# A change to a kernel

A Trainium2 kernel in raw Bass. Each change is traced through the code before it is run; then its result is given, and at the end why.

## The inputs

From the reference program:

~~~python
kernel_name = 'mk_conv_preact_d4_conv_nchw32_r4_824ed0'
~~~

The reference program's inputs, by name, type and shape:

~~~text
x: float32 [16, 32, 64, 64]
L0_conv_weights_r: float32 [4, 32, 32, 8, 16]
L0_conv_weights_i: float32 [4, 32, 32, 8, 16]
L1_conv_gain: float32 [1, 6]
L2_conv_weight: float32 [32, 32, 5, 5]
L3_conv_weights: float32 [32, 32, 64, 64]
~~~

## The kernel

This version passes the check below. Parts that the changes do not touch are left out, as marked.

~~~python
from contextlib import ExitStack
import numpy as np
import concourse.bass as bass
from concourse import mybir
F32 = mybir.dt.float32
F16 = mybir.dt.float16
I32 = mybir.dt.int32
ALU = mybir.AluOpType
ACT = mybir.ActivationFunctionType
AX = mybir.AxisListType
B, C, N = 16, 32, 64
P = 128
Q = B * C // P
IB = P // C
PIX = N * N
CH = 512
NCH = PIX // CH
ROWS = CH // N
SLOT = N // 2
KT = 16
# ... lines 21 to 25 left out
KX = sum(len(b) for b in L0_BLOCKS)
SLOT_AT = [[8 * (f // 2) + 2 * k + f % 2 for k in range(4)] for f in range(SLOT // 4)]
PS = 8
# ... lines 29 to 34 left out
START = 32
# ... lines 36 to 45 left out
    fw = np.stack([np.cos(ang * np.outer(n, kt)), -np.sin(ang * np.outer(n, kt))], 1)
# ... lines 47 to 55 left out
    fw = np.stack([np.cos(ang * np.outer(n, s)), -np.sin(ang * np.outer(n, s))], 1)
# ... lines 57 to 64 left out
    f0 = np.zeros((N, 2, N, 2))
# ... lines 66 to 80 left out
    th = 2 * np.pi / PS * (np.outer(y, y) + np.outer(x, x))
# ... lines 82 to 109 left out
        high = out[k].astype(np.float16)
# ... lines 111 to 118 left out
    th = 2 * np.pi / N * np.outer(a, b)
# ... lines 120 to 122 left out
class Program:
    def __init__(self, nc, ctx, ins, out):
        self.nc, self.ins, self.out, self.names = nc, ins, out, set()
        self.ctx = ctx
        self.X = self.sb(ctx, "X", [P, Q, PIX])
        self.ident = self.sb(ctx, "ident", [P, P])
# ... lines 129 to 135 left out
        self.rstd = self.sb(ctx, "rstd", [P, Q])
        self.shift = self.sb(ctx, "shift", [P, Q])
        self.eps = self.sb(ctx, "eps", [P, 2])
        self.banks = ctx.enter_context(nc.psum_tensor("bank", [P, 8, CH], F32))
        self.psum = [self.banks[:, i] for i in range(8)]
# ... lines 141 to 145 left out
    def sb(self, ctx, name, shape, dt=F32):
        return ctx.enter_context(self.nc.sbuf_tensor(name, shape, dt))
    def sem(self, name):
        assert name not in self.names
        self.names.add(name)
        return self.ctx.enter_context(self.nc.semaphore(name))
    def keep_warm(self, pe, n):
        for _ in range(n):
# ... lines 154 to 158 left out
        at = (NCH + 2) * q
# ... lines 160 to 168 left out
        summed, read, deviation, done = (self.sem(f"{name}_{x}") for x in ("sum", "var", "dev", "norm"))
# ... lines 170 to 173 left out
            def _(sp):
                for t, n in loads:
                    sp.dma_start(t[:], self.ins[n]).then_inc(const, 16)
                for to, of in copies:
                    sp.dma_start(to, of).then_inc(const, 16)
                if loads or copies:
                    sp.wait_ge(const, 16 * (len(loads) + len(copies)))
            @block.tensor
            def _(pe):
                pe.matmul(sm[:, 0:2 * Q], self.pair[:], self.st[:].rearrange("p q t -> p (q t)"),
                          start=True, stop=True).then_inc(summed, 1)
            @block.scalar
            def _(act):
                act.wait_ge(read, 4)
                act.activation(self.sd[:], self.var[:], ACT.Sqrt, bias=self.eps[:, 0:1]).then_inc(deviation, 1)
# ... lines 189 to 202 left out
    def normalise(self, act, dst, q, c, ready, patches=False):
        to, of = dst[:, c * CH:(c + 1) * CH], self.X[:, q, c * CH:(c + 1) * CH]
        if patches:
            to = to.rearrange("p (a y x) -> p a y x", a=PS, x=PS)
            of = of.rearrange("p (y a x) -> p a y x", y=PS, x=PS)
        act.activation(to, of, ACT.Identity,
                       scale=self.rstd[:, bass.ds(q, 1)], bias=self.shift[:, bass.ds(q, 1)]).then_inc(ready, 1)
def kernel_spectra_stage(pr, loads, filt):
    nc, ps = pr.nc, pr.psum
# ... lines 212 to 215 left out
    turned, rows_read = pr.sem("ks_turned"), pr.sem("ks_rows_read")
    made, made_read = pr.sem("ks_made"), pr.sem("ks_made_read")
    stored, step, eps = pr.kf_stored, pr.sem("ks_step"), pr.sem("ks_eps")
    x_groups = pr.ins["x"].rearrange("(q b) c h w -> q (b c) (h w)", b=IB)
    with ExitStack() as ctx:
        spec = [pr.sb(ctx, f"ks_spec{p}", [P, QUADS, 2, IB, N]) for p in range(2)]
        src = [pr.sb(ctx, f"ks_src{p}", [P, C // 2, 2, P]) for p in range(2)]
        rows = [pr.sb(ctx, f"ks_rows{p}", [P, 2, 2 * SLOT, C]) for p in range(2)]
        fw = pr.sb(ctx, "ks_fw", [P, N])
        fh, fh0 = (pr.sb(ctx, f"ks_{n}", [P, 2, P]) for n in ("fh", "fh0"))
        with nc.Block() as block:
            @block.sync
            def _(sp):
# ... lines 229 to 238 left out
                with sp.Fori(0, Q - 1) as i:
                    sp.dma_start(pr.X[:, i, :], x_groups[i]).then_inc(x_loaded, 16)
                    for p in range(2):
                        sp.wait_ge(turned, START + 8 * i + 4 * p + 4)
                        load(2 * i + p + 2, p)
                sp.dma_start(pr.X[:, Q - 1, :], x_groups[Q - 1]).then_inc(x_loaded, 16)
# ... lines 245 to 249 left out
            def _(pe):
                def transform_rows(n, p, m, nth):
                    for g in range(2):
                        if m == 0:
                            pe.wait_ge(loaded[p][g], 16 * nth + 16)
                        pe.wait_ge(rows_read, START + 8 * n + 4 * m + 2 * g - 2)
# ... lines 256 to 260 left out
                        last.then_inc(turned, 1)
                def transform_columns(n, p, u):
                    if u == 0:
                        pe.wait_ge(rows_read, START + 8 * n + 8)
                    pe.wait_ge(made_read, START + 4 * n + u - 1)
                    banks = [ps[4 + 2 * (u % 2) + j] for j in range(2)]
                    def product(f, m, j, part, slots, mats):
                        half, at = slice(j * N, (j + 1) * N), SLOT * part + 4 * f
                        to = (f % 2 * 2 + m) * P
                        return pe.matmul(banks[j][0:slots * C, to:to + P],
                                         rows[p][half, m, at:at + slots].rearrange("p s c -> p (s c)"), mats[half, part],
                                         start=part == 0, stop=part == 1)
# ... lines 273 to 278 left out
                    last.then_inc(made, 1)
# ... lines 280 to 286 left out
                pe.sem_inc(turned, START)
                pe.sem_inc(made, START)
# ... lines 289 to 299 left out
            def _(dve):
# ... lines 301 to 303 left out
                dve.sem_inc(rows_read, START)
                with dve.Fori(0, tiles // 2) as i:
                    for p in range(2):
                        n = 2 * i + p
                        for m in range(2):
# ... lines 309 to 313 left out
                            if m == 0:
                                dve.wait_ge(made, START + 4 * n - 4)
                            for g in range(2):
                                dve.wait_ge(turned, START + 4 * n + 2 * m + g + 1)
                                for r in range(2):
                                    dve.tensor_copy(rows[p][:, m, :, C // 2 * g + r:C // 2 * (g + 1):2],
                                                    ps[2 * g + r][:].rearrange("p (c n) -> p n c", n=N)
                                                    ).then_inc(rows_read, 1)
# ... lines 322 to 324 left out
            def _(act):
                act.sem_inc(made_read, START)
                for p in range(2):
                    act.sem_inc(stored[p], START)
                with act.Fori(0, tiles // 2) as i:
                    for p in range(2):
                        n = 2 * i + p
                        act.wait_ge(stored[p], START + 32 * i)
                        for u in range(4):
                            act.wait_ge(made, START + 4 * n + u + 1)
                            for j in range(2):
                                c = act.copy(spec[p][:, 2 * u:2 * u + 2, :, j:IB:2].rearrange("p f t m k -> p f m t k"),
                                             ps[4 + 2 * (u % 2) + j][:].rearrange("p (f m t k) -> p f m t k", f=2, m=2, t=2))
                            c.then_inc(made_read, 1)
                        act.wait_ge(made_read, START + 4 * n + 4)
                        for part in range(2):
# ... lines 341 to 511 stand in the diff
        with nc.Block() as block:
            @block.sync
            def _(sp):
                for p in range(2):
                    sp.wait_ge(pr.kf_stored[p], START + 16 * (C // IB))
                for w in range(4):
                    for part, n in enumerate(("L0_conv_weights_r", "L0_conv_weights_i")):
                        to = (w % 2 * 2 + part) * C
                        sp.dma_start(wb[to:to + C, w // 2].rearrange("p o x y -> p (o x y)"),
                                     pr.ins[n][w].rearrange("i o x y -> i (o x y)")).then_inc(w_loaded, 16)
                for q in range(Q - 1):
                    sp.wait_ge(negated, S * q + S)
                    for part in range(2):
                        for k in range(4):
                            sp.dma_start(pr.xf[q, part, :, S * k:S * k + S].rearrange("c k n -> c (k n)"),
                                         xm[q % 2][k * C:(k + 1) * C, part].rearrange("p s k r b -> p (s k r b)")
                                         ).then_inc(moved[q % 2], 16)
                    sp.wait_ge(moved[q % 2], 128 * (q // 2) + 128)
                    for w in range(4):
                        for part in range(2):
                            to = (w % 2 * 2 + part) * C
                            n = len(L0_BLOCKS[w])
                            sp.dma_start(xb[to:to + C, w // 2, q, :, 0:n].rearrange("c k x r b -> c k (x r b)"),
# ... lines 535 to 537 left out
            def _(pe):
                filt.spread_largest(pe)
                fwd.products(pe)
            def last_group(eng, copy, blocks):
                eng.wait_ge(negated, S * Q)
                for w in blocks:
                    n = len(L0_BLOCKS[w])
                    for part in range(2):
                        to = (w % 2 * 2 + part) * C
                        for k in range(4):
                            copy(xb[to:to + C, w // 2, Q - 1, S * k:S * k + S, 0:n].rearrange(
                                "c s x r b -> c s (x r b)"),
                                xm[(Q - 1) % 2][k * C:(k + 1) * C, part, :, L0_OFF[w]:L0_OFF[w] + n].rearrange(
# ... lines 551 to 566 stand in the diff
                filt.find_power(dve)
                fwd.low_parts(dve)
# ... lines 569 to 580 stand in the diff
    used = [len(b) for b in L0_BLOCKS]
    PAIR = 4 * K2
    seq = pr.sem("m0_seq")
    with ExitStack() as ctx:
        scaled = pr.sb(ctx, "c2_scaled", [P, C, KS * KS])
        parts = [pr.sb(ctx, f"c2_part{i}", [P, C, KS * KS], F16) for i in range(2)]
        with nc.Block() as block:
            @block.tensor
            def _(pe):
                pe.wait_ge(w_loaded, 16 * 8)
                pe.wait_ge(xb_loaded, 16 * 8 * (Q - 1))
                for t in range(KT // 4):
                    for n in range(PAIR):
                        for w in range(4):
# ... lines 595 to 598 left out
                            at = slice(w % 2 * 2 * C, (w % 2 + 1) * 2 * C)
# ... lines 600 to 604 left out
            def copy_out(copy, t, bank):
                for kt in (2 * bank, 2 * bank + 1):
                    for w in range(4):
                        copy(y[kt % 4 * C:(kt % 4 + 1) * C, t, L0_OFF[w]:L0_OFF[w] + used[w]].rearrange(
                            "p x r b -> p (x r b)"),
                            ps[bank][w * C:(w + 1) * C, kt % 2 * CH // 2:kt % 2 * CH // 2 + used[w] * 2 * B])
            @block.vector
            def _(dve):
                filt.lay_out(dve, scaled, parts, seq)
                for p in range(2):
                    dve.wait_ge(pr.kf_stored[p], START + 16 * (C // IB))
                for t in range(KT // 4):
                    dve.wait_ge(mixed, t + 1)
                    copy_out(dve.tensor_copy, t, 2 * t)
            @block.scalar
            def _(act):
                for p in range(2):
                    act.wait_ge(pr.kf_stored[p], START + 16 * (C // IB))
                for t in range(KT // 4):
                    act.wait_ge(mixed, t + 1)
                    copy_out(act.copy, t, 2 * t + 1)
            @block.gpsimd
            def _(pool):
                for p in range(2):
                    pool.wait_ge(pr.kf_stored[p], START + 16 * (C // IB))
                pool.memset(y[:, :, KX:].rearrange("p s x r b -> p s (x r b)"), 0.0)
def inverse_stage(pr, name, y, slots, modes, mats, rows4, loads, copies):
    nc, ps = pr.nc, pr.psum
# ... lines 633 to 635 left out
    AHEAD = 3
    per = CH // (rows4 * N)
    staged, turned, turned_read = (pr.sem(f"{name}_{n}") for n in ("staged", "turned", "turned_read"))
    made, made_read, turned2, turned2_read = (pr.sem(f"{name}_{n}") for n in
                                              ("made", "made_read", "turned2", "turned2_read"))
    pixels, added, step, next_const = (pr.sem(f"{name}_{n}") for n in ("pixels", "added", "step", "next_const"))
    padded = pr.sem(f"{name}_padded")
    with ExitStack() as ctx:
        yq = pr.sb(ctx, f"{name}_yq", [P, SG, modes, 2, IB])
        cols = pr.sb(ctx, f"{name}_cols", [P, slots, IB, C])
        rows = pr.sb(ctx, f"{name}_rows", [P, N, slots, 2])
        tt = [pr.sb(ctx, f"{name}_tt{p}", [P, CH]) for p in range(4)]
        mh, mh0, mw = mats
        with nc.Block() as block:
            @block.sync
            def _(sp):
                for t, n in loads:
                    sp.dma_start(t[:], pr.ins[n]).then_inc(next_const, 16)
                for to, of in copies:
                    sp.dma_start(to, of).then_inc(next_const, 16)
                sp.wait_ge(next_const, 16 * (len(loads) + len(copies)))
# ... lines 657 to 661 left out
            def _(pool):
                if K < P:
                    pool.memset(cols[K:P], 0.0).then_inc(padded, 1)
                else:
                    pool.sem_inc(padded, 1)
                with pool.Fori(1, Q) as q:
                    pool.wait_ge(turned, START + SG * q)
                    for s in range(SG):
                        stage(pool, q, s)
            @block.tensor
            def _(pe):
                pe.sem_inc(turned, START)
                with pe.Fori(0, Q) as q:
                    def turn(s):
                        pe.wait_ge(staged, SG * q + s + 1)
                        if s >= 4:
                            pe.wait_ge(turned_read, SG * q + s - 3)
                        pe.sem_inc(pr.pace, 1)
                        for b in range(IB):
                            m = pe.transpose(ps[s % 4][0:K, b * P:(b + 1) * P],
                                             yq[:, s].rearrange("p k r b -> p (k r) b")[:, :, b], pr.ident[:])
                        m.then_inc(turned, 1)
# ... lines 684 to 686 left out
                    for s in range(SG):
                        if s + AHEAD < SG:
                            turn(s + AHEAD)
                        pe.wait_ge(turned_read, SG * q + s + 1)
# ... lines 691 to 762 left out
    nc, ps = pr.nc, pr.psum
    SG = SLOT // 4
    turned, first, first_read, made, pixels, added, stored = (pr.sem(f"i3_{n}") for n in (
        "turned", "first", "first_read", "made", "pixels", "added", "stored"))
    turned_read, made_read = ([pr.sem(f"i3_{n}{e}") for e in range(2)] for n in ("turned_read", "made_read"))
# ... lines 768 to 780 left out
            def _(sp):
                for c in range(NCH):
                    for q in range(Q):
                        sp.wait_ge(added, Q * c + q + 1)
                        at = slice(c * CH, (c + 1) * CH)
                        sp.dma_start(out_groups[q][:, at], pr.X[:, q, at]).then_inc(stored, 16)
                sp.wait_ge(stored, 16 * NCH * Q)
            @block.tensor
            def _(pe):
                def turn(b):
                    for a in range(SG * b, SG * b + SG):
                        q, half = a % SG // 2, a % 2
                        if a >= 4:
                            wait_read(pe, turned_read, turned_by, a - 3)
                        for s in range(4):
                            m = pe.transpose(ps[a % 4][:, s * P:(s + 1) * P],
                                             xm[:, 4 * half + s, :, :, IB * q + b].rearrange("p k r -> p (k r)"),
                                             pr.ident[:])
                        m.then_inc(turned, 1)
# ... lines 800 to 866 left out
            def _(act):
                for a in range(SLOT):
                    copy_turned(act, act.copy, 1, a)
                for k in range(SLOT):
                    copy_made(act, act.copy, 1, k)
def l1_edge_stage(pr, means, tables, edge, mm):
    nc, ps = pr.nc, pr.psum
# ... lines 874 to 876 left out
    gained, mask, mats = (pr.sem(f"e1_{n}") for n in ("gained", "mask", "mats"))
# ... lines 878 to 894 left out
            def _(sp):
                sp.dma_start(gain[:], pr.ins["L1_conv_gain"].rearrange("a n -> n a")).then_inc(gained, 16)
            @block.scalar
            def _(act):
                act.wait_ge(seq, 10)
                act.activation(g1[:], g2[:], ACT.Sqrt, bias=sq_eps[:, 0:1]).then_inc(root, 1)
# ... lines 901 to 994 left out
    nc, ps = pr.nc, pr.psum
    ready, turned = pr.sem("p1_ready"), pr.sem("p1_turned")
    turned_read, filtered, added, scaled = (pr.sem(f"p1_{n}") for n in ("turned_read", "filtered", "added", "scaled"))
    finished, step = pr.sem("p1_finished"), pr.sem("p1_step")
    with ExitStack() as ctx:
        src = pr.sb(ctx, "p1_src", [P, PIX])
# ... lines 1001 to 1008 left out
                    def turn(j):
                        pe.wait_ge(ready, NCH * q + j + 1)
                        if j >= 2:
                            pe.wait_ge(turned_read, NCH * q + j - 1)
                        for k in range(4):
                            m = pe.transpose(ps[j % 2][:, k * P:(k + 1) * P],
                                             src[:, (4 * j + k) * P:(4 * j + k + 1) * P], pr.ident[:])
                        m.then_inc(turned, 1)
# ... lines 1017 to 1067 left out
            def _(pool):
                with pool.Fori(0, Q) as q:
                    for j in range(NCH):
                        pool.wait_ge(scaled, NCH * q + j + 1)
                        pool.wait_ge(added, START + NCH * q + j + 1)
                        x = pr.X[:, q, j * CH:(j + 1) * CH].rearrange("p (y a x) -> p a y x", y=PS, x=PS)
                        pool.tensor_tensor(x, x, tmp[j % 2][:].rearrange("p a (y x) -> p a y x", x=PS),
                                           ALU.add).then_inc(finished, 1)
class Filter5:
    def __init__(self, pr, ctx):
        self.pr = pr
        self.raw = pr.sb(ctx, "c2_raw", [P, C, KS * KS])
        self.high, self.low = (pr.sb(ctx, f"c2_{n}", [P, 3, 3, 4, C], F16) for n in ("w_high", "w_low"))
# ... lines 1081 to 1102 left out
    def spread_largest(self, pe):
        bank = self.pr.psum[7]
# ... lines 1105 to 1108 left out
    def find_power(self, dve):
        bank, power = self.pr.psum[7], self.power
# ... lines 1111 to 1134 left out
        for to, of in zip((self.high, self.low), parts):
# ... lines 1136 to 1140 left out
def l2_stage(pr, filt):
    nc, ps = pr.nc, pr.psum
    ready, padded, high, low = ([pr.sem(f"c2_{n}{b}") for b in range(IB)] for n in ("ready", "padded", "high", "low"))
# ... lines 1144 to 1147 left out
    with ExitStack() as ctx:
# ... lines 1149 to 1151 left out
        with nc.Block() as block:
# ... lines 1153 to 1159 left out
            def pad(eng, copy, q, b):
# ... lines 1161 to 1167 left out
                eng.wait_ge(padded[b], PADS * q + 6)
                first, second = R[0:2 * C, b], R[2 * C:P, b]
                even, odd = (first, second) if b % 2 == 0 else (second, first)
                copy(even[:, 0:HP:HP - 1, :], even[:, 1:HP - 2:HP - 4, :]).then_inc(padded[b], 1)
                copy(odd[:, HP - 2, :], odd[:, HP - 3, :]).then_inc(padded[b], 1)
                copy(odd[:, HP - 1, :], odd[:, 1, :]).then_inc(padded[b], 1)
            def low_part(eng, q, b):
                eng.wait_ge(high[b], q + 1)
                eng.tensor_tensor(rl[:, q, b].rearrange("p k w -> p (k w)"), R[:, b].rearrange("p k w -> p (k w)"),
                                  rh[:, q, b].rearrange("p k w -> p (k w)"), ALU.subtract).then_inc(low[b], 1)
            @block.scalar
            def _(act):
                act.wait_ge(scales, 1)
                def group(q, pads):
                    def normalise(b):
                        at = slice(b * C, (b + 1) * C)
                        act.wait_ge(low[b], START + q)
                        for p in range(4 if pads else 2):
                            to, of = parity(q, b, p)
                            act.activation(to, of, ACT.Identity, scale=nrm[at, 0, bass.ds(q, 1)],
                                           bias=nrm[at, 1, bass.ds(q, 1)]).then_inc(ready[b], 1)
# ... lines 1189 to 1191 left out
                    for b in range(IB):
# ... lines 1193 to 1199 left out
                        act.copy(rh[:, q, b].rearrange("p k w -> p (k w)"), R[:, b].rearrange("p k w -> p (k w)")
                                 ).then_inc(high[b], 1)
# ... lines 1202 to 1205 left out
            def _(pool):
                for b in range(IB):
                    pool.sem_inc(low[b], START)
                with pool.Fori(1, Q) as q:
                    for b in range(IB):
                        low_part(pool, q, b)
            @block.tensor
            def _(pe):
                pr.keep_warm(pe, 26)
                for q in range(Q):
                    for n in range(TILES // 2):
# ... lines 1217 to 1219 left out
                        def product(odd, oy, ky, kx, t, rows, start, stop):
                            b = 2 * pair + odd
                            w = ((filt.high, filt.high, filt.low), (filt.high_odd, filt.high_odd, filt.low_odd))[odd][t]
                            d = (rh, rl, rh)[t]
                            y, x = HALF * half + 2 - ky, 2 - kx
                            return pe.matmul(ps[2 * n + (oy + odd) % 2][2 * oy * C:2 * (oy + 1) * C, :],
                                             w[rows, ky, kx, 2 * oy:2 * oy + 2].rearrange("p o c -> p (o c)"),
                                             d[rows, q, b, y:y + HALF, x:x + HN], start=start, stop=stop)
# ... lines 1228 to 1234 left out
                        for i, (kx, t) in enumerate(terms):
                            for odd in range(2):
                                for oy in range(2):
                                    first = 2 * C * ((oy + odd) % 2)
                                    m = product(odd, oy, 2 * oy, kx, t, slice(first, first + 2 * C), False,
# ... lines 1240 to 1242 left out
            def _(dve):
                dve.sem_inc(added, START)
                dve.tensor_scalar(nrm[:, 0, :], pr.rstd[:], X_UP, None, ALU.mult)
                dve.tensor_scalar(nrm[:, 1, :], pr.shift[:], X_UP, None, ALU.mult).then_inc(scales, 1)
                dve.wait_ge(scales, 1)
                for b in range(IB):
                    at = slice(b * C, (b + 1) * C)
                    for p in range(2, 4):
                        to, of = parity(0, b, p)
                        dve.tensor_scalar(to, of, nrm[at, 0, 0:1], nrm[at, 1, 0:1], ALU.mult, ALU.add
                                          ).then_inc(ready[b], 1)
                    pad(dve, dve.tensor_copy, 0, b)
                    low_part(dve, 0, b)
                with dve.Fori(0, Q) as q:
                    for n in range(TILES // 2):
# ... lines 1258 to 1264 left out
                        for odd, oy, ox in np.ndindex(2, 2, 2):
                            b = 2 * (n % 2) + odd
                            at = slice(b * C, (b + 1) * C)
                            o = 2 * oy + ox
                            x = pr.X[at, q, :].rearrange("p (y r x s) -> p y r x s", r=2, x=HN, s=2)[
                                :, HALF * half:HALF * half + HALF, oy, :, ox]
                            of = ps[2 * n + (oy + odd) % 2][o * C:(o + 1) * C, :]
                            dve.scalar_tensor_tensor(x, of.rearrange("p (y x) -> p y x", x=HN),
                                                     filt.power[at, 2:3], x, ALU.mult, ALU.add).then_inc(added, 1)
                    dve.wait_ge(added, START + 32 * q + 32)
                    for c in range(NCH // 2, NCH):
                        pr.chunk_stats(dve, q, c, step)
# ... lines 1277 to 1283 stand in the diff
                load_kernel_spectra(sp, pr, kf0, 0, 0, loaded0)
            @block.tensor
            def _(pe):
                fwd.products(pe)
            @block.vector
            def _(dve):
# ... lines 1290 to 1298 stand in the diff
            at = (2 * s2 + part) * C
            sp.dma_start(to[at:at + C].rearrange("c j o k -> c j (o k)"),
                         pr.kf[2 * i + s2, pair * 2 * C:(pair + 1) * 2 * C, part].rearrange(
                             "(j c) t n -> c j (t n)", j=2)).then_inc(loaded, 16)
def l3_mix_stage(pr, xm, kf0, loaded):
    nc, ps = pr.nc, pr.psum
    PAIRS = SLOT // 8
    UNITS = 4
    H = N // 2
    staged, copied, mixed, mixed_read, fix, zeroed = (pr.sem(f"m3_{n}") for n in (
        "staged", "copied", "mixed", "mixed_read", "fix", "zeroed"))
    with ExitStack() as ctx:
        kf = [kf0, pr.sb(ctx, "m3_kf1", [P, 2, C, N])]
        xp = [pr.sb(ctx, f"m3_xp{p}", [P, 2, H, 2, 2 * B]) for p in range(2)]
        def spectrum(i, l, j, s2):
            at = (2 * (l // 2) + j) * C
            return xm[at:at + C, 2 * i + s2, H * (l % 2):H * (l % 2) + H]
# ... lines 1316 to 1319 left out
        def clear(eng, half):
            eng.memset(xp[half][0:2 * C, :, :, 1], 0.0)
            return eng.memset(xp[half][2 * C:P, :, :, 0], 0.0)
        with nc.Block() as block:
            @block.sync
            def _(sp):
                load_kernel_spectra(sp, pr, kf[1], 0, 1, loaded[1])
                with sp.Fori(1, PAIRS) as i:
                    for p in range(2):
                        sp.wait_ge(mixed, START + UNITS * i + 2 * p - 2)
                        load_kernel_spectra(sp, pr, kf[p], i, p, loaded[p])
            @block.gpsimd
            def _(pool):
                clear(pool, 0).then_inc(zeroed, 1)
            @block.vector
            def _(dve):
                def stage(i, l):
                    for j in range(2):
                        dve.tensor_copy(real(l, j, 0), spectrum(i, l, j, 0).rearrange("p k r b -> p k (r b)"))
                        for s2 in range(2):
                            of, to = spectrum(i, l, j, s2), imaginary(l, j, s2)
# ... lines 1341 to 1361 left out
            def _(pe):
                pe.sem_inc(mixed, START)
                pr.keep_warm(pe, 16)
                pe.wait_ge(zeroed, 2)
                with pe.Fori(0, PAIRS) as i:
                    for l in range(UNITS):
# ... lines 1368 to 1373 left out
                        pe.sem_inc(pr.pace, 1)
# ... lines 1375 to 1383 left out
            def _(act):
                act.sem_inc(mixed_read, START)
# ... lines 1386 to 1413 left out
def matrices(pr, ctx, shapes, dt=F32):
    tiles = [pr.sb(ctx, f"c_{n}", shape, dt) for n, shape in shapes]
    return tiles, [(t, n) for t, (n, _) in zip(tiles, shapes)]
def four_layers(nc, ins, out, stop=None):
    with ExitStack() as ctx:
        pr = Program(nc, ctx, ins, out)
# ... lines 1420 to 1422 left out
        with ExitStack() as first:
            filt = Filter5(pr, first)
            with ExitStack() as layer:
                fwd, fwd_loads = matrices(pr, layer, [("l0_fw", [P, 2, 4 * KT]), ("l0_fh", [P, 2, 2 * KX])], F16)
# ... lines 1427 to 1453 left out
        with ExitStack() as layer:
            xm = pr.sb(layer, "xm", [P, SLOT // 4, N, 2, B])
# ... lines 1456 to 1466 left out
        def _(sp):
            og = pr.out.rearrange("(q b) c h w -> q (b c) (h w)", b=IB)
            for q in range(Q):
                sp.dma_start(og[q], pr.X[:, q, :]).then_inc(s, 16)
            sp.wait_ge(s, 64)
_INS = ["x", "L0_conv_weights_r", "L0_conv_weights_i", "L1_conv_gain", "L2_conv_weight", "L3_conv_weights"]
def kernel(**inputs):
# ... lines 1474 to 1478 left out
    ins = {n: nc.dram_tensor(f"in_{n}", a.shape, F16 if a.dtype == np.float16 else F32, kind="ExternalInput").ap()
# ... lines 1480 to 1484 left out
~~~

## The check

Each version is built for the chip and then run in the instruction-level simulator with its race detector on. The run must end, and the outputs must be finite and agree with the reference within bounds. A version can fail by a data race, a semaphore race, a deadlock, NaN or inf, wrong values, a read of memory that it has not written, or a refusal by the build. The simulator fills memory that was never written with NaN and refuses most reads of bytes that still belong to an earlier tile.

## Change 1, to the kernel above

~~~diff
--- before.py
+++ after.py
@@ -341,171 +341,164 @@
                             act.dma_start(pr.kf[:, :, part, n, :].rearrange("s p n -> p s n"),
                                           spec[p][:, :, part].rearrange("p s o k -> p s (o k)")).then_inc(stored[p], 16)
 class Forward:
-    def __init__(self, pr, ctx, name, mats, slot_at, rows_by_act, norm_by_act, norm_by_dve):
+    AHEAD = 3
+    RING = 4
+    def __init__(self, pr, ctx, name, mats, slot_at, rows_by_act, normal_by):
         self.pr, self.slot_at = pr, slot_at
-        self.norm_by_act, self.norm_by_dve = norm_by_act, norm_by_dve
-        self.by = [1 if j % 2 and rows_by_act else 0 for j in range(NCH)]
+        self.S = len(slot_at)
+        self.RW = 2 * 2 * 4 * self.S
         self.fw, self.fh, self.fh0 = mats
+        per = NCH // self.S
+        place = {(0, q, j): 2 * (NCH * q + j) for q in range(Q) for j in range(NCH)}
+        place |= {(1, q, s): 2 * (NCH * q + NCH + per * s + 2) + 1 for q in range(Q) for s in range(self.S)}
+        self.units = sorted(place, key=place.get)
+        self.at = {u: n for n, u in enumerate(self.units)}
+        self.rows_by = ["act" if j in rows_by_act else "dve" for j in range(NCH)]
+        self.normal_by = normal_by
         self.turned, self.turned_read, self.high, self.made, self.kept = (
             pr.sem(f"{name}_{n}") for n in ("turned", "turned_read", "high", "made", "kept"))
-        self.ready = [pr.sem(f"{name}_ready{c}") for c in range(NCH)]
-        self.rows_read = [pr.sem(f"{name}_rows_read{e}") for e in range(2)]
-        self.S = len(slot_at)
-        self.G = NCH + self.S
-        self.RW = 2 * 2 * 4 * self.S
-        self.src = pr.sb(ctx, f"{name}_src", [P, PIX])
-        self.th, self.tl = ([pr.sb(ctx, f"{name}_{n}{p}", [P, CH], F16) for p in range(4)] for n in ("th", "tl"))
-        self.rows = pr.sb(ctx, f"{name}_rows", [P, N, 2, 4 * self.S])
-        self.ch, self.cl = (pr.sb(ctx, f"{name}_{n}", [P, IB, 4 * self.S, C], F16) for n in ("ch", "cl"))
-    def wait_rows(self, pe, q, j):
-        for e in range(2):
-            n = self.by[:j + 1].count(e)
-            if n:
-                pe.wait_ge(self.rows_read[e], self.by.count(e) * q + n)
+        self.ready = {e: pr.sem(f"{name}_ready_{e}") for e in ("act", "dve", "pool")}
+        self.rows_read = {e: pr.sem(f"{name}_rows_read_{e}") for e in ("act", "dve")}
+        self.src = pr.sb(ctx, f"{name}_src", [P, self.RING, CH])
+        self.th, self.tl = (pr.sb(ctx, f"{name}_{n}", [P, self.RING, CH], F16) for n in ("th", "tl"))
+        self.rows = [pr.sb(ctx, f"{name}_rows{p}", [P, N, 2, 4 * self.S]) for p in range(2)]
+    def normal_count(self, e, q, j):
+        return sum(self.normal_by(*divmod(m, NCH)) == e for m in range(NCH * q + j + 1))
+    def rows_count(self, e, q, j):
+        return self.rows_by.count(e) * q + self.rows_by[:j + 1].count(e)
+    def wait_evicted(self, eng, n):
+        kind, q, i = self.units[n]
+        if kind:
+            eng.wait_ge(self.kept, self.S * q + i + 1)
+        else:
+            e = self.rows_by[i]
+            eng.wait_ge(self.rows_read[e], self.rows_count(e, q, i))
+    def wait_source_free(self, eng, q, j):
+        m = NCH * q + j - self.RING
+        if m >= 0:
+            eng.wait_ge(self.turned, self.at[0, m // NCH, m % NCH] + 1)
     def products(self, pe):
-        ps, S, G, RW = self.pr.psum, self.S, self.G, self.RW
-        AHEAD = 3
+        ps, width = self.pr.psum, self.fh.shape[-1]
         def product(to, h, l, m):
             pe.matmul(to, h, m[:, 0], start=True, stop=False)
             pe.matmul(to, h, m[:, 1], start=False, stop=False)
             return pe.matmul(to, l, m[:, 0], start=False, stop=True)
-        pe.sem_inc(self.turned, START)
+        def turn(n):
+            kind, q, i = self.units[n]
+            if n >= self.RING:
+                pe.wait_ge(self.turned_read, n - self.RING + 1)
+            if kind == 0:
+                e = self.normal_by(q, i)
+                pe.wait_ge(self.ready[e], self.normal_count(e, q, i))
+                for k in range(4):
+                    m = pe.transpose(ps[n % 4][:, k * P:(k + 1) * P],
+                                     self.src[:, (NCH * q + i) % self.RING, k * P:(k + 1) * P], self.pr.ident[:])
+            else:
+                if i == 0:
+                    for e in ("act", "dve"):
+                        if e in self.rows_by:
+                            pe.wait_ge(self.rows_read[e], self.rows_count(e, q, NCH - 1))
+                for k in range(4):
+                    m = pe.transpose(ps[n % 4][:, k * P:(k + 1) * P],
+                                     self.rows[q % 2][:, :, :, self.slot_at[i][k]].rearrange("p h r -> p (h r)"),
+                                     self.pr.ident[:])
+            m.then_inc(self.turned, 1)
+        def multiply(n):
+            kind, q, i = self.units[n]
+            pe.wait_ge(self.turned_read, n + 1)
+            if n >= 4:
+                self.wait_evicted(pe, n - 4)
+            bank, th, tl = ps[4 + n % 4], self.th[:, n % self.RING], self.tl[:, n % self.RING]
+            for k in range(4):
+                at = slice(k * P, (k + 1) * P)
+                w = width if kind else self.RW
+                m = product(bank[:, k * w:(k + 1) * w], th[:, at], tl[:, at], self.fh if kind else self.fw)
+            if kind and i == 0 and self.fh0 is not None:
+                for b in range(IB):
+                    at = slice(b * P, b * P + C)
+                    m = product(bank[0:C, b * width:(b + 1) * width], th[:, at], tl[:, at], self.fh0)
+            m.then_inc(self.made, 1)
         self.pr.keep_warm(pe, 7)
-        with pe.Fori(0, Q) as q:
-            def turn(j):
-                pe.wait_ge(self.ready[j], q + 1)
-                if j >= 4:
-                    pe.wait_ge(self.turned_read, G * q + j - 3)
-                for k in range(4):
-                    at = (4 * j + k) * P
-                    m = pe.transpose(ps[j % 4][:, k * P:(k + 1) * P], self.src[:, at:at + P], self.pr.ident[:])
-                m.then_inc(self.turned, 1)
-            for j in range(AHEAD):
-                turn(j)
-            for j in range(NCH):
-                if j + AHEAD < NCH:
-                    turn(j + AHEAD)
-                pe.wait_ge(self.turned_read, G * q + j + 1)
-                if j < 4:
-                    pe.wait_ge(self.kept, START + S * q + j - 3)
-                else:
-                    self.wait_rows(pe, q, j - 4)
-                for k in range(4):
-                    at = slice(k * P, (k + 1) * P)
-                    m = product(ps[4 + j % 4][:, k * RW:(k + 1) * RW], self.th[j % 4][:, at], self.tl[j % 4][:, at],
-                                self.fw)
-                m.then_inc(self.made, 1)
-            self.wait_rows(pe, q, NCH - 1)
-            def turn_columns(s):
-                if s >= 4:
-                    pe.wait_ge(self.turned_read, G * q + NCH + s - 3)
-                for k in range(4):
-                    m = pe.transpose(ps[s % 4][:, k * P:(k + 1) * P],
-                                     self.rows[:, :, :, self.slot_at[s][k]].rearrange("p h r -> p (h r)"),
-                                     self.pr.ident[:])
-                m.then_inc(self.turned, 1)
-            for s in range(AHEAD):
-                turn_columns(s)
-            for s in range(S):
-                if s + AHEAD < S:
-                    turn_columns(s + AHEAD)
-                pe.wait_ge(self.turned_read, G * q + NCH + s + 1)
-                if s >= 4:
-                    pe.wait_ge(self.kept, START + S * q + s - 3)
-                width = self.fh.shape[-1]
-                for b in range(IB):
-                    at = slice(4 * s, 4 * s + 4)
-                    m = product(ps[4 + s % 4][:, b * width:(b + 1) * width],
-                                self.ch[:, b, at].rearrange("p s c -> p (s c)"),
-                                self.cl[:, b, at].rearrange("p s c -> p (s c)"), self.fh)
-                if s == 0 and self.fh0 is not None:
-                    for b in range(IB):
-                        m = product(ps[4][0:C, b * width:(b + 1) * width], self.ch[:, b, 0], self.cl[:, b, 0],
-                                    self.fh0)
-                m.then_inc(self.made, 1)
-    def copy_rows(self, eng, copy, q, j):
-        eng.wait_ge(self.made, self.G * q + j + 1)
-        copy(self.rows[:, ROWS * j:ROWS * j + ROWS].rearrange("p h r k -> p (h r k)"),
-             self.pr.psum[4 + j % 4][:, 0:4 * self.RW]).then_inc(self.rows_read[self.by[j]], 1)
-    def high_parts(self, act, keep, looped=True):
-        pr, ps, S, G = self.pr, self.pr.psum, self.S, self.G
-        act.sem_inc(self.kept, START)
-        def group(q, more):
-            def normalise_next(f):
-                if more and f in self.norm_by_act:
-                    c = self.norm_by_act[f]
-                    pr.normalise(act, self.src, q + 1, c, self.ready[c])
-            for j in range(NCH):
-                act.wait_ge(self.turned, START + G * q + j + 1)
-                if j >= 4:
-                    act.wait_ge(self.made, G * q + j - 3)
-                act.copy(self.th[j % 4][:], ps[j % 4][:]).then_inc(self.high, 1)
-                normalise_next(j)
-                if j > 1 and self.by[j - 2]:
-                    self.copy_rows(act, act.copy, q, j - 2)
-            for j in range(NCH - 2, NCH):
-                if self.by[j]:
-                    self.copy_rows(act, act.copy, q, j)
-            def keep_filling(s):
-                act.wait_ge(self.made, G * q + NCH + s + 1)
-                keep(q, s).then_inc(self.kept, 1)
-            for s in range(S):
-                act.wait_ge(self.turned, START + G * q + NCH + s + 1)
-                act.copy(self.ch[:, :, 4 * s:4 * s + 4].rearrange("p b s c -> p s b c"),
-                         ps[s % 4][:].rearrange("p (s b c) -> p s b c", s=4, b=IB)).then_inc(self.high, 1)
-                normalise_next(NCH + s)
-                if s >= 3:
-                    keep_filling(s - 3)
-            for s in range(S - 3, S):
-                keep_filling(s)
-        for c in range(4, NCH):
-            pr.normalise(act, self.src, 0, c, self.ready[c])
-        if looped:
-            with act.Fori(0, Q - 1) as q:
-                group(q, True)
+        for n in range(self.AHEAD):
+            turn(n)
+        for n in range(len(self.units)):
+            if n + self.AHEAD < len(self.units):
+                turn(n + self.AHEAD)
+            multiply(n)
+    def copy_rows(self, eng, e, copy, n):
+        kind, q, j = self.units[n]
+        if kind or self.rows_by[j] != e:
+            return
+        eng.wait_ge(self.made, n + 1)
+        if q >= 2:
+            eng.wait_ge(self.turned, self.at[1, q - 2, self.S - 1] + 1)
+        copy(self.rows[q % 2][:, ROWS * j:ROWS * j + ROWS].rearrange("p h r k -> p (h r k)"),
+             self.pr.psum[4 + n % 4][:, 0:4 * self.RW]).then_inc(self.rows_read[e], 1)
+    def normalise(self, eng, e, q, j):
+        pr = self.pr
+        if q >= Q or self.normal_by(q, j) != e:
+            return
+        self.wait_source_free(eng, q, j)
+        to, of = self.src[:, (NCH * q + j) % self.RING], pr.X[:, q, j * CH:(j + 1) * CH]
+        scale, shift = pr.rstd[:, q:q + 1], pr.shift[:, q:q + 1]
+        if e == "act":
+            m = eng.activation(to, of, ACT.Identity, scale=scale, bias=shift)
         else:
-            for q in range(Q - 1):
-                group(q, True)
-        group(Q - 1, False)
+            m = eng.tensor_scalar(to, of, scale, shift, ALU.mult, ALU.add)
+        m.then_inc(self.ready[e], 1)
+    def high_parts(self, act, keep):
+        ps, units = self.pr.psum, self.units
+        def evict(n):
+            kind, q, i = units[n]
+            self.copy_rows(act, "act", act.copy, n)
+            if kind:
+                act.wait_ge(self.made, n + 1)
+                keep(q, i, ps[4 + n % 4]).then_inc(self.kept, 1)
+        for j in range(NCH):
+            if j < self.RING:
+                self.normalise(act, "act", 0, j)
+        for n, (kind, q, i) in enumerate(units):
+            act.wait_ge(self.turned, n + 1)
+            if n >= self.RING:
+                act.wait_ge(self.made, n - self.RING + 1)
+            if kind == 0:
+                act.copy(self.th[:, n % self.RING], ps[n % 4][:]).then_inc(self.high, 1)
+                self.normalise(act, "act", *divmod(NCH * q + i + self.RING, NCH))
+            else:
+                act.copy(self.th[:, n % self.RING].rearrange("p (b s c) -> p s b c", b=IB, s=4),
+                         ps[n % 4][:].rearrange("p (s b c) -> p s b c", s=4, b=IB)).then_inc(self.high, 1)
+            if n >= self.AHEAD:
+                evict(n - self.AHEAD)
+        for n in range(len(units) - self.AHEAD, len(units)):
+            evict(n)
     def low_parts(self, dve):
-        pr, ps, S, G = self.pr, self.pr.psum, self.S, self.G
-        def normalise(q, c):
-            at = slice(c * CH, (c + 1) * CH)
-            dve.tensor_scalar(self.src[:, at], pr.X[:, q, at], pr.rstd[:, bass.ds(q, 1)], pr.shift[:, bass.ds(q, 1)],
-                              ALU.mult, ALU.add).then_inc(self.ready[c], 1)
-        def group(q, more):
-            def normalise_next(f):
-                if more and f in self.norm_by_dve:
-                    normalise(q + 1, self.norm_by_dve[f])
-            for j in range(NCH):
-                dve.wait_ge(self.high, G * q + j + 1)
-                dve.tensor_tensor(self.tl[j % 4][:], ps[j % 4][:], self.th[j % 4][:], ALU.subtract
+        ps, units = self.pr.psum, self.units
+        for j in range(self.RING):
+            self.normalise(dve, "dve", 0, j)
+        for n, (kind, q, i) in enumerate(units):
+            dve.wait_ge(self.high, n + 1)
+            if kind == 0:
+                dve.tensor_tensor(self.tl[:, n % self.RING], ps[n % 4][:], self.th[:, n % self.RING], ALU.subtract
                                   ).then_inc(self.turned_read, 1)
-                normalise_next(j)
-                if j and not self.by[j - 1]:
-                    self.copy_rows(dve, dve.tensor_copy, q, j - 1)
-            if not self.by[NCH - 1]:
-                self.copy_rows(dve, dve.tensor_copy, q, NCH - 1)
-            for s in range(S):
-                dve.wait_ge(self.high, G * q + NCH + s + 1)
-                at = slice(4 * s, 4 * s + 4)
-                dve.tensor_tensor(self.cl[:, :, at].rearrange("p b s c -> p s b c"),
-                                  ps[s % 4][:].rearrange("p (s b c) -> p s b c", s=4, b=IB),
-                                  self.ch[:, :, at].rearrange("p b s c -> p s b c"), ALU.subtract
+                self.normalise(dve, "dve", *divmod(NCH * q + i + self.RING, NCH))
+            else:
+                sorted_by = "p (b s c) -> p s b c"
+                dve.tensor_tensor(self.tl[:, n % self.RING].rearrange(sorted_by, b=IB, s=4),
+                                  ps[n % 4][:].rearrange("p (s b c) -> p s b c", s=4, b=IB),
+                                  self.th[:, n % self.RING].rearrange(sorted_by, b=IB, s=4), ALU.subtract
                                   ).then_inc(self.turned_read, 1)
-                normalise_next(NCH + s)
-        for c in range(4):
-            normalise(0, c)
-        with dve.Fori(0, Q - 1) as q:
-            group(q, True)
-        group(Q - 1, False)
+            if n >= self.AHEAD:
+                self.copy_rows(dve, "dve", dve.tensor_copy, n - self.AHEAD)
+        for n in range(len(units) - self.AHEAD, len(units)):
+            self.copy_rows(dve, "dve", dve.tensor_copy, n)
 def l0_forward_stage(pr, filt, mats, xb, wb, w_loaded, xb_loaded, y):
     nc, ps = pr.nc, pr.psum
     negated, moved = pr.sem("f0_negated"), [pr.sem(f"f0_moved{g}") for g in range(2)]
     S = KT // 4
     with ExitStack() as ctx:
-        fwd = Forward(pr, ctx, "f0", mats, [[S * k + s for k in range(4)] for s in range(S)],
-                      False, {1: 0, 3: 1, 5: 2, 7: 3, 9: 4, 11: 5}, {8: 6, 10: 7})
+        def normal_by(q, j):
+            return "dve" if j in ((0, 1) if q == 0 else (2,)) else "act" if j in ((2,) if q == 0 else (6,)) else "pool"
+        fwd = Forward(pr, ctx, "f0", mats, [[S * k + s for k in range(4)] for s in range(S)], (1, 5), normal_by)
         size = 2 * S * KX * 2 * IB
         xm = [y.rearrange("p t x r b -> p (t x r b)")[:, g * size:(g + 1) * size].rearrange(
             "p (t s x r b) -> p t s x r b", t=2, s=S, x=KX, r=2) for g in range(2)]
@@ -551,16 +544,16 @@
                                     "c s x r b -> c s (x r b)"))
             @block.scalar
             def _(act):
-                def keep(q, s):
+                def keep(q, s, bank):
                     if s == 0 and q >= 2:
                         act.wait_ge(moved[q % 2], 128 * (q // 2))
                     if s == 0 and q == 0:
                         for p in range(2):
                             act.wait_ge(pr.kf_stored[p], START + 16 * (C // IB))
-                    made = ps[4 + s % 4][:, 0:IB * 2 * KX].rearrange("p (b k r) -> p k r b", b=IB, r=2)
+                    made = bank[:, 0:IB * 2 * KX].rearrange("p (b k r) -> p k r b", b=IB, r=2)
                     act.copy(xm[q % 2][:, 0, s], made)
                     return act.copy(xm[q % 2][:, 1, s, :, 1, :], made[:, :, 0, :])
-                fwd.high_parts(act, keep, False)
+                fwd.high_parts(act, keep)
                 last_group(act, act.copy, (0, 1))
             @block.vector
             def _(dve):
@@ -569,12 +562,16 @@
                 last_group(dve, dve.tensor_copy, (2, 3))
             @block.gpsimd
             def _(pool):
-                for q in range(Q):
-                    for s in range(S):
-                        pool.wait_ge(fwd.kept, START + S * q + s + 1)
-                        pool.tensor_tensor(xm[q % 2][:, 1, s, :, 0, :],
+                for j in range(fwd.RING):
+                    fwd.normalise(pool, "pool", 0, j)
+                for kind, q, i in fwd.units:
+                    if kind == 0:
+                        fwd.normalise(pool, "pool", *divmod(NCH * q + i + fwd.RING, NCH))
+                    else:
+                        pool.wait_ge(fwd.kept, S * q + i + 1)
+                        pool.tensor_tensor(xm[q % 2][:, 1, i, :, 0, :],
                                            pr.zero[:].unsqueeze(2).broadcast_to([P, KX, IB]),
-                                           xm[q % 2][:, 0, s, :, 1, :], ALU.subtract).then_inc(negated, 1)
+                                           xm[q % 2][:, 0, i, :, 1, :], ALU.subtract).then_inc(negated, 1)
 def l0_mix_stage(pr, filt, xb, wb, w_loaded, xb_loaded, y):
     nc, ps = pr.nc, pr.psum
     mixed = pr.sem("m0_mixed")
@@ -1277,7 +1274,9 @@
                     pr.group_stats(dve, q, step)
 def l3_forward_stage(pr, mats, xm, kf0, loaded0):
     with ExitStack() as ctx:
-        fwd = Forward(pr, ctx, "f3", mats, SLOT_AT, True, {2: 0, 4: 1, 6: 2, 8: 3}, {9: 4, 10: 5, 12: 6, 14: 7})
+        def normal_by(q, j):
+            return "dve" if q == 0 and j < 2 else "act" if q == 0 and j == 2 else "pool"
+        fwd = Forward(pr, ctx, "f3", mats, SLOT_AT, (3, 7), normal_by)
         with pr.nc.Block() as block:
             @block.sync
             def _(sp):
@@ -1290,9 +1289,12 @@
                 fwd.low_parts(dve)
             @block.scalar
             def _(act):
-                fwd.high_parts(act, lambda q, s: act.copy(
-                    xm[:, s, :, :, bass.ds(IB * q, IB)].rearrange("p k r b -> p b r k"),
-                    pr.psum[4 + s % 4][:].rearrange("p (b r k) -> p b r k", b=IB, r=2)))
+                fwd.high_parts(act, lambda q, s, bank: act.copy(
+                    xm[:, s, :, :, IB * q:IB * q + IB], bank[:].rearrange("p (b r k) -> p k r b", b=IB, r=2)))
+            @block.gpsimd
+            def _(pool):
+                for m in range(NCH * Q):
+                    fwd.normalise(pool, "pool", *divmod(m, NCH))
 def load_kernel_spectra(sp, pr, to, i, pair, loaded):
     for s2 in range(2):
         for part in range(2):
~~~

### Trace

1. Hunks in order.
   - `Forward.__init__`: adds `AHEAD`, `RING`, `units`/`at`, per-engine `ready` and `rows_read`. `src`, `th`, `tl` become 4-slot rings, `rows` becomes two buffers, and `ch`/`cl` go.
   - `products`: one loop over units; banks n%4 for transposes, 4+n%4 for products.
   - `copy_rows`, `normalise`, `high_parts`, `low_parts`: unrolled over units; the START offsets on `turned` and `kept` go.
   - `l0_forward_stage`: `normal_by`, rows (1, 5) on act, `keep` takes a bank, and Pool normalises and negates.
   - `l3_forward_stage`: rows (3, 7) on act, a new Pool block, and `keep` without `bass.ds`.

2. Constants. Q = 512/128 = 4, IB = 4, NCH = 4096/512 = 8. For f0, S = KT//4 = 4, so RW = 64 and per = 2. For f3, S = 8, so RW = 128, 4*RW = 512 and per = 1. Products of either kind fit one 512-column fp32 bank.

3. Unit order. Row units sit at place 2(8q+j). Column units sit at 2(8q+8+per*s+2)+1. For f0 the columns have halves 8q+10+2s: q=0 gives 10, 12, 14, 16; q=1 gives 18 to 24; q=2 gives 26, 28, 30, 32; q=3 gives 34, 36, 38, 40. All keys differ and there are 48 units.

4. Are ring writes ordered? Act writes `th[:, n%4]` after `act.wait_ge(self.made, n - self.RING + 1)`, so PE has finished product n-4. DVE writes `tl` after `high` n+1, which follows that act wait. PE overwrites bank n%4 after `turned_read` n-3, which comes after both readers, since DVE's subtract waited for act's copy. These three uses close.

5. `src` slots. `normalise` for chunk m+4 waits `turned` of chunk m. `turn` waits `ready[e]` at `normal_count(e, q, i)`, and each `ready` semaphore has one incrementing engine. For n=0 in f0, `normal_by(0,0)` is "dve" and the count is 1; DVE's opening loop over j<4 supplies chunks 0 and 1, act chunk 2, Pool chunk 3. Later chunks are issued at the unit of chunk m-4. Each source write precedes its reader.

6. Bank 7 at the start of f0: `spread_largest` and `find_power` use it. `multiply(3)` writes 4+3 = 7 without `wait_evicted`, but it waits `turned_read` 4, which DVE signals only in `low_parts`, placed after `find_power`. The instructions inside `find_power` are left out; the printed order supports the reuse.

7. Is `rows[q % 2]` safe to overwrite? At q=2 the copy waits `turned` of (1,0,S-1). In f0 that unit has key 33, right behind (0,2,0) at 32. The copy of (0,2,0) is issued three units later, and `turn` of its successor was issued two iterations before its product, so the wait can be met.

8. Can PE reach every column turn? Iteration k of `products` issues `turn(k+3)` and then `multiply(k)`. So `turn(n)` is issued at k=n-3, when products up to n-4 have been issued. For kind 1 and i==0 it runs `pe.wait_ge(self.rows_read[e], self.rows_count(e, q, NCH - 1))`. That needs the rows of (0,q,7) copied, and `copy_rows` waits `self.made, n + 1` of that unit. The requirement is index(1,q,0) - index(0,q,7) at least 4.

9. First trip, q=0: (0,0,7) is index 7, (0,1,0), (0,1,1), (0,1,2) are 8, 9, 10, and (1,0,0) with key 21 is 11. The distance is 4. `turn(11)` runs at k=8, after `multiply(7)`. DVE copies row unit 7 during unit 10, whose turn ran at k=7. The wait is satisfied.

10. Middle trip, q=1: (0,1,7) has key 30. Then come 32, (1,0,3)? That column unit has half 16, hence key 33, then 34, 36, and (1,1,0) at 37. The distance is 5. For q=2, (0,2,7) has key 46, followed by 48, 49, 50, 52, 53, again distance 5. Both proceed.

11. Last trip, q=3: no rows of a fifth group exist. (0,3,7) has key 62, (1,2,3) has 65, and (1,3,0) has 69. Counting down from 48 units, (1,3,0..3) are 44 to 47, (1,2,3) is 43 and (0,3,7) is 42. The distance is 2.

12. Following PE there: at k=41, `turn(44)` comes before `multiply(41)`. Rows on act are j=1, 5; DVE has the other six, j=7 included. `rows_count("dve", 3, 7)` = 6*3+6 = 24. The 24th increment is the copy of unit 42, behind `eng.wait_ge(self.made, 43)`. `made` stands at 41 at most, because `multiply(41)` and `multiply(42)` follow `turn(44)` in PE's program. No other engine increments `made`. PE waits for DVE's copy and DVE waits for PE's product: a cycle. The Trainium skill's TensorE page lets only weight loads move ahead, with matmuls in program order, so nothing lifts `multiply(42)` over the wait.

13. Does f3 share it? (0,3,7) has key 62, then (1,2,5), (1,2,6), (1,2,7) have 63, 65, 67, and (1,3,0) has 69. The distance is 4, so f3 would pass that point. Its `RING` is equal and its Pool loop follows chunk order with `wait_source_free`.

14. Could something earlier in f0 fail? `keep` at q=2 waits `moved[0]` 128, from SP's 8 DMAs of 16 after `negated` 4. Pool negates group 0 at column units long before (1,2,0). The `th` layout "(b s c)" matches the slices `k*P` per image, and `bank[:, 0:IB * 2 * KX]` matches `b*width`. Pool's `tensor_scalar` reads and writes only SBUF, so no PSUM operand reaches GpSimd. Buffers shrink overall, `src` from 4096 to 2048 columns, against a second `rows`. No earlier fault appears in the printed lines.

15. Weighing: the cycle at unit 44 of the layer 0 forward stage holds on every schedule, since it needs only PE's program order and the count 24. The ring, bank and source accesses before it are closed by named waits. The forecast is a deadlock in the first forward stage, at the last group's first column turn.

Verdict before the run: it deadlocks (chance of passing: 3 in 100).

### Result

The version deadlocked.

~~~text
DeadlockException: Deadlock detected!
simulate(): machine quiescent with 21 timeline(s) still parked — deadlock:
  core 0 I-1143: parked on SemWait { wait: SyncWait { sync_type: semaphore, id: 127, ant_name: Some("f0_negated"), wait_mode: sem_ge_imm, wait_value: Some(12), wait_reg: None }, receive_overhead_ns: 0 }
  core 0 I-2000: parked on SemWait { wait: SyncWait { sync_type: semaphore, id: 139, ant_name: Some("f0_rows_read_dve"), wait_mode: sem_ge_imm, wait_value: Some(24), wait_reg: None }, receive_overhead_ns: 29 }
  core 0 I-2308: parked on SemWait { wait: SyncWait { sync_type: semaphore, id: 130, ant_name: Some("f0_turned"), wait_mode: sem_ge_imm, wait_value: Some(45), wait_reg: None }, receive_overhead_ns: 4 }
  core 0 I-2520: parked on SemWait { wait: SyncWait { sync_type: semaphore, id: 132, ant_name: Some("f0_high"), wait_mode: sem_ge_imm, wait_value: Some(45), wait_reg: None }, receive_overhead_ns: 7 }
  core 0 I-2615: parked on SemWait { wait: SyncWait { sync_type: semaphore, id: 134, ant_name: Some("f0_kept"), wait_mode: sem_ge_imm, wait_value: Some(11), wait_reg: None }, receive_overhead_ns: 35 }
[cut]
~~~

## Trying a fix

Step 12 found this fault. PE stands at `f0_rows_read_dve` 24, before unit 44, and ACT at `f0_turned` 45; DVE at `f0_high` 45 has not reached its copy of row unit 42. `f0_kept` 11 and `f0_negated` 12 follow. The `+ 2` in `place` must leave three units between (0,3,7) and (1,3,0); moving only PE's wait leaves DVE's copy behind later units.

~~~diff
--- before.py
+++ after.py
@@ -351,5 +351,6 @@
         per = NCH // self.S
         place = {(0, q, j): 2 * (NCH * q + j) for q in range(Q) for j in range(NCH)}
-        place |= {(1, q, s): 2 * (NCH * q + NCH + per * s + 2) + 1 for q in range(Q) for s in range(self.S)}
+        lag = self.AHEAD * per - 1
+        place |= {(1, q, s): 2 * (NCH * q + NCH + per * s + lag) + 1 for q in range(Q) for s in range(self.S)}
         self.units = sorted(place, key=place.get)
         self.at = {u: n for n, u in enumerate(self.units)}
~~~

The lag is 5 in f0 and stays 2 in f3. In f0, (0,3,7) becomes unit 40 and (1,3,0) stays 44, so DVE's copy at unit 43 precedes PE's need. The later columns delay `rows` reuse: the copy of unit 18, at iteration 21, waits for unit 23, whose turn PE issues before product 20; unit 30 likewise waits for 35. Both can be met. The main risk is a second fault in f3 or later, which this run never reached. Chance of passing: 84 in 100.

The patched version passed the check.

The patched version passes, f3 included, which supports the forecast's counts for units 18 and 30; it was not run on a chip. The patch cures the fault by order alone: no wait was removed or weakened. In f0 it gives up some interleaving, since seven column units now follow the last row unit instead of five. f3 keeps its order, with no distance to spare, so no other place needs mending.

## Why change 1 failed

The deciding rule comes from the code: each engine meets its waits in its own program order, so the row products that a first column turn needs must stand before that turn in PE's program, and their rows must be copied out before any unit that the copying engine can reach only after that turn. The same waits would hang a chip (not run). The old kernel issued all of a group's row products, then `self.wait_rows(pe, q, NCH - 1)`, then the column turns.

The trace in hindsight. The trace's forecast was right, on the real cause. Steps 8, 11 and 12 decided it: distance 2 where 4 is needed, `made` at most 41, and the value 24 that the message prints.

Step 12 is false in one place: "DVE waits for PE's product". DVE never reaches the wait for `made` 43; it is parked on `f0_high` 45, one link of a second ring through act's `f0_turned` 45. Delaying PE's turn alone would therefore not have sufficed.

The distances in steps 9 to 11 recount as 4, 5, 5 and 2. Step 6 leaned on left-out lines of `find_power`. Step 13 on f3 recounts as 4; the first run stopped in f0 and did not settle it, while the patched version keeps f3's order and passed.

To carry over. When an unrolled pipeline merges two kinds of unit into one order with a fixed look-ahead, compute for every group, the last above all, the distance from the last producer to the first dependent turn. Where, as here, the copies trail by the look-ahead, it must be greater than the look-ahead; in any case check where the copying engine's own stream places the eviction.
